# A bound on the number of outstanding indirect DMAs on the Pool queue, in the logit scatter of the preparation phase and the row gathers of the attention phase

A Trainium2 kernel in raw Bass, reviewed for correctness before it was run.

## The reference

~~~python
import numpy as np
import jax
import jax.numpy as jnp
def _softmax(x, axis=-1):
    return jax.nn.softmax(x, axis=axis)
def _gelu(x):
    return jax.nn.gelu(x, approximate=True)
def _silu(x):
    return jax.nn.silu(x)
def _sigmoid(x):
    return jax.nn.sigmoid(x)
def _layernorm(x, axis=-1, eps=1e-05):
    m = jnp.mean(x, axis=axis, keepdims=True)
    v = jnp.var(x, axis=axis, keepdims=True)
    return (x - m) / jnp.sqrt(v + eps)
def _scatter_add(tgt, idx, src, axis=0):
    return tgt.at[idx].add(src)
def _segment_sum(src, seg, n):
    return jax.ops.segment_sum(src, seg, n)
kernel_name = 'mk_gnn_ffn_d1_gnn_r8_624727'
def setup_inputs(seed: int=0):
    np.random.seed(seed)
    _w = jnp.asarray
    def _rec_inputs():
        import jax
        import jax.numpy as jnp
        _gk = jax.random.key(seed)
        x = -0.0003713 + 1 * jax.random.normal(jax.random.fold_in(_gk, 1), (6250, 256), jnp.float32)
        _s = jax.random.randint(jax.random.fold_in(_gk, 2), (100000,), 0, 6250, jnp.int32)
        _d = jax.random.randint(jax.random.fold_in(_gk, 3), (100000,), 0, 6250, jnp.int32)
        _loop = jnp.arange(6250, dtype=jnp.int32)
        src = jnp.concatenate([_s, _d, _loop])
        dst = jnp.concatenate([_d, _s, _loop])
        _o = jnp.argsort(dst, stable=True)
        src = src[_o]
        dst = dst[_o]
        return (x, src, dst)
    x, src, dst = _rec_inputs()
    def _L0_gnn_setup():
        import jax, jax.numpy as jnp
        import numpy as np
        N = 6250
        E = 100000
        IN_DIM = 256
        HID = 64
        HEADS = 4
        NEG_SLOPE = 0.2
        def _gat_forward(x, edge_index, W, att_src, att_dst, bias):
            n = x.shape[0]
            h = (x @ W).reshape(n, HEADS, HID)
            a_src = jnp.einsum('nhf,hf->nh', h, att_src)
            a_dst = jnp.einsum('nhf,hf->nh', h, att_dst)
            loop = jnp.arange(n, dtype=edge_index.dtype)
            src = jnp.concatenate([edge_index[0], loop])
            dst = jnp.concatenate([edge_index[1], loop])
            e = jax.nn.leaky_relu(a_src[src] + a_dst[dst], NEG_SLOPE)
            m = jax.ops.segment_max(e, dst, num_segments=n)
            num = jnp.exp(e - m[dst])
            denom = jax.ops.segment_sum(num, dst, num_segments=n)
            alpha = num / denom[dst]
            msg = alpha[:, :, None] * h[src]
            out = jax.ops.segment_sum(msg, dst, num_segments=n)
            out = out.reshape(n, HEADS * HID) + bias
            return jax.nn.relu(out)
        key = jax.random.key(seed)
        k1, k2, k3, k4, k5, k6 = jax.random.split(key, 6)
        x = jax.random.normal(k1, (N, IN_DIM), dtype=jnp.float32)
        edge_index = jax.random.randint(k2, (2, E), 0, N, dtype=jnp.int64)
        W = jax.random.normal(k3, (IN_DIM, HEADS * HID), dtype=jnp.float32) / np.sqrt(IN_DIM)
        att_src = jax.random.normal(k4, (HEADS, HID), dtype=jnp.float32) / np.sqrt(HID)
        att_dst = jax.random.normal(k5, (HEADS, HID), dtype=jnp.float32) / np.sqrt(HID)
        bias = jnp.zeros((HEADS * HID,), dtype=jnp.float32)
        return {'x': x, 'edge_index': edge_index, 'W': W, 'att_src': att_src, 'att_dst': att_dst, 'bias': bias}
    _L0_gnn_all = _L0_gnn_setup()
    _L0_gnn_in = {k: v for k, v in _L0_gnn_all.items() if k in ('W', 'att_src', 'att_dst', 'bias')}
    del _L0_gnn_all
    def _L0_ffn_setup():
        import jax, jax.numpy as jnp
        import numpy as np
        C = 256
        EPS = 1e-05
        N_ITERS = 30
        def _layernorm(x, w, bias):
            mu = jnp.mean(x, axis=-1, keepdims=True)
            var = jnp.mean(jnp.square(x - mu), axis=-1, keepdims=True)
            return (x - mu) * jax.lax.rsqrt(var + EPS) * w + bias
        key = jax.random.key(seed)
        kx, kw, kb, klw, klb = jax.random.split(key, 5)
        x = jax.random.normal(kx, (8, 256, C), dtype=jnp.float32)
        bound = 1.0 / np.sqrt(C)
        W = jax.random.uniform(kw, (C, C), minval=-bound, maxval=bound, dtype=jnp.float32)
        b = jax.random.uniform(kb, (C,), minval=-bound, maxval=bound, dtype=jnp.float32)
        ln_w = jnp.ones((C,), dtype=jnp.float32)
        ln_b = jnp.zeros((C,), dtype=jnp.float32)
        return {'x': x, 'ln_w': ln_w, 'ln_b': ln_b, 'W': W, 'b': b}
    _L0_ffn_all = _L0_ffn_setup()
    _L0_ffn_in = {k: v for k, v in _L0_ffn_all.items() if k in ('ln_w', 'ln_b', 'W', 'b')}
    del _L0_ffn_all
    return {'x': x, 'src': src, 'dst': dst, 'L0_gnn_W': _L0_gnn_in['W'], 'L0_gnn_att_src': _L0_gnn_in['att_src'], 'L0_gnn_att_dst': _L0_gnn_in['att_dst'], 'L0_gnn_bias': _L0_gnn_in['bias'], 'L0_ffn_ln_w': _L0_ffn_in['ln_w'], 'L0_ffn_ln_b': _L0_ffn_in['ln_b'], 'L0_ffn_W': _L0_ffn_in['W'], 'L0_ffn_b': _L0_ffn_in['b']}
def reference(x, src, dst, L0_gnn_W, L0_gnn_att_src, L0_gnn_att_dst, L0_gnn_bias, L0_ffn_ln_w, L0_ffn_ln_b, L0_ffn_W, L0_ffn_b):
    import jax
    import jax.numpy as jnp
    def _L0_gnn_ref(x, edge_index, W, att_src, att_dst, bias):
        import jax, jax.numpy as jnp
        import numpy as np
        N = 6250
        E = 100000
        IN_DIM = 256
        HID = 64
        HEADS = 4
        NEG_SLOPE = 0.2
        def _gat_forward(x, edge_index, W, att_src, att_dst, bias):
            n = x.shape[0]
            h = (x @ W).reshape(n, HEADS, HID)
            a_src = jnp.einsum('nhf,hf->nh', h, att_src)
            a_dst = jnp.einsum('nhf,hf->nh', h, att_dst)
            loop = jnp.arange(n, dtype=edge_index.dtype)
            src = jnp.concatenate([edge_index[0], loop])
            dst = jnp.concatenate([edge_index[1], loop])
            e = jax.nn.leaky_relu(a_src[src] + a_dst[dst], NEG_SLOPE)
            m = jax.ops.segment_max(e, dst, num_segments=n)
            num = jnp.exp(e - m[dst])
            denom = jax.ops.segment_sum(num, dst, num_segments=n)
            alpha = num / denom[dst]
            msg = alpha[:, :, None] * h[src]
            out = jax.ops.segment_sum(msg, dst, num_segments=n)
            out = out.reshape(n, HEADS * HID) + bias
            return jax.nn.relu(out)
        return _gat_forward(x, edge_index, W, att_src, att_dst, bias)
    def _L0_ffn_ref(x, ln_w, ln_b, W, b):
        import jax, jax.numpy as jnp
        import numpy as np
        C = 256
        EPS = 1e-05
        N_ITERS = 30
        def _layernorm(x, w, bias):
            mu = jnp.mean(x, axis=-1, keepdims=True)
            var = jnp.mean(jnp.square(x - mu), axis=-1, keepdims=True)
            return (x - mu) * jax.lax.rsqrt(var + EPS) * w + bias
        def step(h, _):
            h = h + 0.01 * jnp.tanh(h)
            h = h * jax.nn.sigmoid(h)
            h = _layernorm(h, ln_w, ln_b)
            h = jnp.einsum('bsc,dc->bsd', h, W) + b
            return (h, None)
        x, _ = jax.lax.scan(step, x, None, length=N_ITERS)
        return x
    edge_index = jnp.stack([src, dst])
    x = x + _L0_gnn_ref(_layernorm(x, axis=-1), edge_index, L0_gnn_W, L0_gnn_att_src, L0_gnn_att_dst, L0_gnn_bias)
    x = x + _L0_ffn_ref(_layernorm(x, axis=-1)[None], L0_ffn_ln_w, L0_ffn_ln_b, L0_ffn_W, L0_ffn_b)[0]
    return x
_drawn_inputs = setup_inputs
def setup_inputs(seed=0):
    import zlib
    import numpy as np
    out = dict(_drawn_inputs(seed))
    spreads = {'L0_gnn_bias': (0.0, 0.1), 'L0_ffn_ln_w': (1.0, 0.2), 'L0_ffn_ln_b': (0.0, 0.1)}
    factors = {}
    for name, (base, spread) in spreads.items():
        noise = np.random.default_rng([zlib.crc32(name.encode()), seed]).standard_normal(out[name].shape)
        drawn = base * np.exp(spread * noise) if base else spread * noise
        out[name] = jnp.asarray(drawn.astype(out[name].dtype))
    for name, factor in factors.items():
        out[name] = (out[name] * factor).astype(out[name].dtype)
    return out
~~~

## The kernel before

This version passed the check below.

Parts that the change does not touch are left out, as marked.

~~~python
import concourse.bass as bass
from concourse import mybir
from contextlib import ExitStack
F32 = mybir.dt.float32
I32 = mybir.dt.int32
U32 = mybir.dt.uint32
BF16 = mybir.dt.bfloat16
ALU = mybir.AluOpType
ACT = mybir.ActivationFunctionType
AX = mybir.AxisListType
N, C, H, HID = 6250, 256, 4, 64
E_IN = 206250
P = 128
NT = -(-N // P)
NX = NT + NT % 2
NODES = P * NT
FULL = N // NT
REST = N - FULL * NT
assert FULL == P - 1
HR = HID + 1
SUMS = H * HR
ROW = SUMS + H
T = 13
STEPS = 124
CW = T * STEPS
EPAD = P * CW
E_LAST = E_IN - (P - 1) * CW
assert 0 < E_LAST <= CW
R = 4
TURNS = STEPS // R
assert TURNS * R == STEPS
L = T + 1
SB = 403
NSB = EPAD // SB
assert NSB * SB == EPAD and NSB == 4 * P and CW == 4 * SB
NS = NT + 1
SQ = 10
assert NS % SQ == 0
QT = 7
NQ = NT // QT
assert NQ * QT == NT
NEG = -1.0e30
SLOPE = 0.2
EPS = 1e-5
PAD_DST = 8191
ITERS = 30
CH = 2
NC = NX // CH
U = 5
assert NC % U == 0 and CH == 2
HS = 100.0
class Chain:
    def __init__(self, eng, sem):
        self.eng, self.sem, self.base, self.n, self.reg = eng, sem, 0, 0, 0
    def add(self, ins):
        self.n += 1
        return ins.then_inc(self.sem, 1)
    def mark(self):
        return self.base + self.n
    def wait(self, mark=None):
        self.eng.wait_ge(self.sem, self.reg + (self.mark() if mark is None else mark))
def turns(eng, count, body, chain=None, written=1):
    for i in range(written):
        start = chain.n if chain else 0
        body(i)
    if written == count:
        return
    if chain:
        per = chain.n - start
        chain.base, chain.n = chain.base + chain.n, 0
    with eng.Fori(written, count) as i:
        if chain:
            chain.reg = (i - written) * per
        body(i)
    if chain:
        assert chain.n == per
        chain.base, chain.n, chain.reg = chain.base + per * (count - written), 0, 0
def back(i, u, lag, ring):
    turns_back = (max(lag - u, 0) + ring - 1) // ring
    if isinstance(i, int) and i < turns_back:
        return None
    return i - turns_back, u - lag + turns_back * ring
def schedule(stages, ring):
    def body(i):
        for u in range(ring):
            for stage, lag in stages:
                at = back(i, u, lag, ring)
                if at:
                    stage(*at)
    return body
def drain(stages, ring, steps):
    for extra in range(max(lag for _, lag in stages)):
        for stage, lag in stages:
            if lag > extra:
                k = steps + extra - lag
                stage(k // ring, k % ring)
def part_tiles(b):
    return b * QT, NX if b == NQ - 1 else (b + 1) * QT
def wait_count(eng, sem, count):
    if isinstance(count, int) and count <= 0:
        return
    eng.wait_ge(sem, count)
def node_rows(ap, b):
    t0, t1 = b * QT, (b + 1) * QT
    pieces = []
    for p0, p1 in ((0, FULL // 16 * 16), (FULL // 16 * 16, FULL)):
        pieces.append((p0, p1, t0, t1, ap[p0 * NT:p1 * NT, :].rearrange("(p i) c -> p i c", i=NT)[:, t0:t1, :]))
    n = min(max(REST - t0, 0), QT)
    if n:
        pieces.append((FULL, P, t0, t0 + n, ap[FULL * NT + t0:FULL * NT + t0 + n, :].rearrange("(a i) c -> a i c", a=1)))
    return pieces
def build(nc, x, src, dst, gW, att_src, att_dst, gbias, ln_w, ln_b, fW, fb, out):
    dram = dict(
        srcp=nc.dram_tensor("srcp", (EPAD,), U32).ap(),
        dstp=nc.dram_tensor("dstp", (NSB, SB), I32).ap(),
        haug=nc.dram_tensor("haug", (NODES, ROW), F32).ap(),
        adn=nc.dram_tensor("adn", (NODES, 2 * H), F32).ap(),
        adz=nc.dram_tensor("adz", (EPAD + NODES, H), F32).ap(),
        sums=nc.dram_tensor("sums", (EPAD + 1, ROW), F32).ap(),
    )
    with ExitStack() as ctx:
        sb = lambda name, shape, dt=F32: ctx.enter_context(nc.sbuf_tensor(name, shape, dt))
        sem = lambda name: ctx.enter_context(nc.semaphore(name))
        res = dict(
            ident=sb("ident", [P, P]),
            ones=sb("ones", [P, P]),
            X=sb("X", [P, NX, C]),
            half_neg=sb("half_neg", [P, NX]),
            bst=sb("bst", [P, NX, 6]),
            mv=sb("mv", [P, NX, 2]),
            ve=sb("ve", [P, NX]),
            rstd=sb("rstd", [P, NX]),
            nmr=sb("nmr", [P, NX]),
            adsum=sb("adsum", [P, NT, 2 * H]),
            eself=sb("eself", [P, NT, H]),
            end_idx=sb("end_idx", [P, NT], U32),
            e1_idx=sb("e1_idx", [P, 1], U32),
            maskneg=sb("maskneg", [P, P]),
            tail=sb("tail", [P, ROW]),
            WT=sb("WT", [P, 2, C]),
            b100=sb("b100", [P, C]),
        )
        with ExitStack() as mid:
            sbm = lambda name, shape, dt=F32: mid.enter_context(nc.sbuf_tensor(name, shape, dt))
# ... lines 145 to 148 left out
def prepare(nc, sem, res, dram, x, src, dst, gW, att_src, att_dst, gbias, ln_w, ln_b, fW, fb):
# ... lines 150 to 152 left out
    KEEP, ZC, AD = res["KEEP"], res["ZC"], res["AD"]
    srcp, dstp, haug, adn, adz, sums = (dram[n] for n in ("srcp", "dstp", "haug", "adn", "adz", "sums"))
    RL = 6
    WID = ROW + 2 * H
    ZR = (EPAD + NODES) // P
    assert ZR * P == EPAD + NODES
    with ExitStack() as ctx:
        sb = lambda name, shape, dt=F32: ctx.enter_context(nc.sbuf_tensor(name, shape, dt))
        pb = lambda name: ctx.enter_context(nc.psum_tensor(name, [P, 512], F32))
        D = sb("D", [P, CW], I32)
# ... lines 163 to 181 left out
        JB = 4
# ... lines 183 to 187 left out
        LR = sb("LR", [P, RL, SB], I32)
# ... lines 189 to 193 left out
        W = sb("W", [P, 2, C])
# ... lines 195 to 232 left out
        s_adz0 = sem("s_adz0")
        s_scat = sem("s_scat")
        s_adn = sem("s_adn")
        s_ad0 = sem("s_ad0")
# ... lines 237 to 251 left out
        with nc.Block() as block:
            @block.sync
            def _(sp):
# ... lines 255 to 263 left out
                        sp.dma_start(X[p0:p1, t0:t1, :], rows).then_inc(s_x[b], 16)
                sp.wait_ge(s_zero, 1)
                for q in range(4):
                    sp.dma_start(adz.rearrange("(p c) h -> p (c h)", p=P)[:, q * ZR:(q + 1) * ZR],
                                 raw[:, 0:ZR // 4 + 1, :].rearrange("p c h -> p (c h)")[:, 0:ZR]).then_inc(s_adz0, 16)
                sp.wait_ge(s_pads, 1)
                even = E_IN // P * P
                sp.dma_start(srcp[0:even].rearrange("(p c) -> p c", p=P), src[0:even].rearrange("(p c) -> p c", p=P)).then_inc(s_misc, 16)
                sp.dma_start(srcp[even:E_IN].rearrange("(a c) -> a c", a=1), src[even:E_IN].rearrange("(a c) -> a c", a=1)).then_inc(s_misc, 16)
                sp.dma_start(srcp[E_IN:EPAD].rearrange("(a c) -> a c", a=1), pads[:, :]).then_inc(s_misc, 16)
                sp.dma_start(sums[EPAD:EPAD + 1, :], nullrow[:, :]).then_inc(s_misc, 16)
                for b in range(NQ):
                    sp.wait_ge(s_hrow, (b + 1) * QT)
                    sp.dma_start(haug.rearrange("(p i) c -> p i c", i=NT)[:, b * QT:(b + 1) * QT, :],
                                 hrow[:, b % 2, :, :]).then_inc(s_hst[b % 2], 16)
                sp.wait_ge(s_adsum, NT)
                sp.dma_start(adn.rearrange("(p i) c -> p i c", i=NT), adsum[:, :, :]).then_inc(s_adn, 16)
                sp.wait_ge(s_scat, 16 * NT)
                sp.dma_start(raw[:, :, :], adz[0:EPAD, :].rearrange("(p c) h -> p c h", c=CW)).then_inc(s_raw, 16)
                sp.wait_ge(s_hst[0], 16 * ((NQ + 1) // 2))
                sp.wait_ge(s_hst[1], 16 * (NQ // 2))
                sp.wait_ge(s_misc, 16 * 4)
            @block.scalar
            def _(act):
                act.dma_start(W[:, :, :], gW.rearrange("(k p) n -> p k n", p=P)).then_inc(s_in, 16)
                act.dma_start(attb[:, 0, :], att_src.rearrange("h f -> (h f)").partition_broadcast(P)).then_inc(s_in, 16)
                act.dma_start(attb[:, 1, :], att_dst.rearrange("h f -> (h f)").partition_broadcast(P)).then_inc(s_in, 16)
                act.dma_start(gbb[:, :], gbias.partition_broadcast(P)).then_inc(s_in, 16)
                act.dma_start(fWs[:, :, :], fW.rearrange("(k p) n -> p k n", p=P)).then_inc(s_in, 16)
                act.dma_start(lnwb[:, :], ln_w.partition_broadcast(P)).then_inc(s_in, 16)
                act.dma_start(lnbb[:, :], ln_b.partition_broadcast(P)).then_inc(s_in, 16)
                with nc.allow_non_contiguous_dma(reason="a bias as a column"):
                    act.dma_start(fbc[:, :], fb.rearrange("(k p) -> p k", p=P)).then_inc(s_in, 16)
                def normalise(t):
                    if t >= 2:
                        act.wait_ge(s_xt, t - 1)
                    act.wait_ge(s_rstd, t + 1)
                    nc.scalar.activation(xn[:, t % 2, :], X[:, t, :], ACT.Identity,
                                         scale=rstd[:, t:t + 1], bias=nmr[:, t:t + 1]).then_inc(s_xn, 1)
                def copy_x(t):
                    act.wait_ge(s_xt, t + 1)
                    if t >= 2:
                        act.wait_ge(s_h, t - 1)
                    nc.scalar.activation(xT[:, t % 2, :, :], ps_xt[t % 2][:, 0:C].rearrange("p (k n) -> p k n", k=2),
                                         ACT.Copy).then_inc(s_xtc, 1)
                def copy_logits(t):
                    act.wait_ge(s_hrow, t + 1)
                    nc.scalar.activation(adsum[:, t, :], ps_h[t % 2][:, ROW:WID], ACT.Copy).then_inc(s_adsum, 1)
                for t in range(NT + 2):
                    if t < NT:
                        normalise(t)
                    if 1 <= t < NT + 1:
                        copy_x(t - 1)
                    if t >= 2:
                        copy_logits(t - 2)
            @block.gpsimd
            def _(pool):
                ch = Chain(pool, s_pprep)
                g = nc.gpsimd
                g.memset(D[96:P, E_LAST:CW], PAD_DST).then_inc(s_dpad, 1)
                pool.wait_ge(s_dpad, 1)
                g.iota(iota_i[:, :], pattern=[[1, P]], base=0, channel_multiplier=0)
                g.iota(part_i[:, :], pattern=[[0, 1]], base=0, channel_multiplier=1)
                g.iota(nid_i[:, :], pattern=[[1, NS]], base=0, channel_multiplier=NT)
                g.memset(ones[:, :], 1.0).then_inc(s_iota, 1)
                g.memset(pads[:, :], 0)
                ch.add(g.memset(nullrow[:, :], 0.0))
                ch.wait()
                g.memset(nullrow[:, SUMS:ROW], NEG).then_inc(s_pads, 1)
                ch.add(g.memset(half_neg[:, :], -0.5))
                def find_rows(q):
                    pool.wait_ge(s_cidx, q + 1)
                    if q == 0:
                        pool.wait_ge(s_dstp, 16)
                    for i in range(q * SQ, (q + 1) * SQ):
                        if i >= RL:
                            pool.wait_ge(s_cnt2, i - RL + 1)
                        pool.indirect_dma_start(out=LR[:, i % RL, :], out_offset=None, in_=dstp[:, :],
                                                in_offset=bass.IndirectOffsetOnAxis(ap=cidx[:, i:i + 1], axis=0),
                                                ).then_inc(s_lr[i % RL], 16)
                def roots(b):
                    t0, t1 = b * QT, (b + 1) * QT
                    pool.wait_ge(s_stats, b + 1)
                    ch.wait()
                    ch.add(g.tensor_tensor(rstd[:, t0:t1], ve[:, t0:t1], half_neg[:, t0:t1], ALU.pow))
                    ch.wait()
                    ch.add(g.tensor_tensor(nmr[:, t0:t1], rstd[:, t0:t1], mv[:, t0:t1, 0], ALU.mult))
                    ch.wait()
                    g.tensor_scalar(nmr[:, t0:t1], nmr[:, t0:t1], -1.0, None, ALU.mult).then_inc(s_rstd, t1 - t0)
                find_rows(0)
                roots(0)
                roots(1)
                find_rows(1)
                roots(2)
                roots(3)
                find_rows(2)
                roots(4)
                roots(5)
                find_rows(3)
                roots(6)
                find_rows(4)
                pool.wait_ge(s_adz0, 16 * 4)
                pool.wait_ge(s_begin, 1)
                for t in range(NT):
                    pool.wait_ge(s_adsum, t + 1)
                    pool.indirect_dma_start(out=adz[:, :], out_offset=bass.IndirectOffsetOnAxis(ap=begin_idx[:, t:t + 1], axis=0),
                                            in_=adsum[:, t, 0:H], in_offset=None).then_inc(s_scat, 16)
                pool.wait_ge(s_adn, 16)
                pool.indirect_dma_start(out=ad0[:, :], out_offset=None, in_=adn[:, :],
                                        in_offset=bass.IndirectOffsetOnAxis(ap=first_idx[:, 0:1], axis=0)).then_inc(s_ad0, 16)
            @block.vector
            def _(dve):
                ch = Chain(dve, s_dprep)
                v = nc.vector
                v.memset(X[96:P, REST:NX, :], 0.0)
                v.memset(X[0:96, NT:NX, :], 0.0).then_inc(s_xpad, 1)
                v.memset(raw[:, 0:ZR // 4 + 1, :], 0.0).then_inc(s_zero, 1)
                ch.add(v.memset(W2[:, :, :], 0.0))
                dve.wait_ge(s_iota, 1)
                v.tensor_copy(iota_k[:, :], iota_i[:, :])
                v.tensor_copy(nid[:, :], nid_i[:, :])
                ch.add(v.tensor_copy(part[:, :], part_i[:, :]))
                ch.wait()
                v.tensor_scalar(ident[:, :], iota_k[:, :], part[:, :], None, ALU.is_equal)
                ch.add(v.tensor_scalar(tri[:, :], iota_k[:, :], part[:, :], None, ALU.is_lt))
                dve.wait_ge(s_d, 48)
                v.tensor_copy(first[:, :], D[:, 0:1])
                ch.add(v.tensor_copy(lasts[:, :], D[:, SB - 1:CW:SB]))
                ch.wait()
                for j in range(4):
                    last = v.tensor_scalar(lastd[:, j, :], ident[:, :], lasts[:, j:j + 1], None, ALU.mult)
                last.then_inc(s_lastd, 1)
                v.tensor_copy(first_idx[:, :], first[:, :])
                dve.wait_ge(s_lastbc, 1)
                def count_blocks(q):
                    for i in range(q * SQ, (q + 1) * SQ):
                        if i >= JB:
                            dve.wait_ge(s_cnt1, i - JB + 1)
                        v.tensor_scalar(junk1[:, i % JB, :], ps_last[:, :], nid[:, i:i + 1], 0.0, ALU.is_lt, ALU.add,
                                        accum_out=cnt1[:, i:i + 1]).then_inc(s_cnt1, 1)
                    dve.wait_ge(s_cnt1, (q + 1) * SQ)
                    v.tensor_copy(cidx[:, q * SQ:(q + 1) * SQ], cnt1[:, q * SQ:(q + 1) * SQ]).then_inc(s_cidx, 1)
                def count_edges(q):
                    for i in range(q * SQ, (q + 1) * SQ):
                        dve.wait_ge(s_lr[i % RL], 16 * (i // RL + 1))
                        if i >= JB:
                            dve.wait_ge(s_cnt2, i - JB + 1)
                        v.tensor_scalar(junk2[:, i % JB, :], LR[:, i % RL, :], nid[:, i:i + 1], 0.0, ALU.is_lt, ALU.add,
                                        accum_out=cnt2[:, i:i + 1]).then_inc(s_cnt2, 1)
                def stats(b):
                    t0, t1 = b * QT, (b + 1) * QT
                    dve.wait_ge(s_x[b], 48 if t0 < REST else 32)
                    for t in range(t0, t1):
                        last = v.bn_stats(bst[:, t, :], X[:, t, :])
                    ch.add(last)
                    ch.wait()
                    for t in range(t0, t1):
                        last = v.bn_aggr(mv[:, t, :], bst[:, t, :])
                    ch.add(last)
                    ch.wait()
                    v.tensor_scalar(ve[:, t0:t1], mv[:, t0:t1, 1], EPS, None, ALU.add).then_inc(s_stats, 1)
                def rows(t):
                    b = t // QT
                    dve.wait_ge(s_h, t + 1)
                    if b >= 2 and t % QT == 0:
                        dve.wait_ge(s_hst[b % 2], 16 * (b // 2))
                    v.tensor_tensor(hrow[:, b % 2, t % QT, :], ps_h[t % 2][:, 0:ROW], brow[:, :], ALU.add).then_inc(s_hrow, 1)
                count_blocks(0)
                stats(0)
                stats(1)
                dve.wait_ge(s_in, 16 * 8)
                for k in range(2):
                    for a in range(2):
                        last = v.tensor_tensor(wprod[:, k, a, :], W[:, k, :], attb[:, a, :], ALU.mult)
                ch.add(last)
                ch.wait()
                for k in range(2):
                    for a in range(2):
                        last = v.tensor_reduce(W2[:, k, SUMS + a * H:SUMS + (a + 1) * H],
                                               wprod[:, k, a, :].rearrange("p (h f) -> p h f", h=H),
                                               axis=AX.X, op=ALU.add)
                ch.add(last)
                for k in range(2):
                    v.tensor_copy(W2[:, k, 0:SUMS].rearrange("p (h f) -> p h f", h=H)[:, :, 0:HID],
                                  W[:, k, :].rearrange("p (h f) -> p h f", h=H))
                v.memset(brow[:, 0:SUMS], 1.0)
                ch.add(v.memset(brow[:, SUMS:ROW], 0.0))
                ch.wait()
                v.tensor_copy(brow[:, 0:SUMS].rearrange("p (h f) -> p h f", h=H)[:, :, 0:HID],
                              gbb[:, :].rearrange("p (h f) -> p h f", h=H))
                v.tensor_tensor(W2[:, :, ROW + H:WID], W2[:, :, SUMS:ROW], W2[:, :, ROW:ROW + H],
                                ALU.add).then_inc(s_wf, 1)
                count_edges(0)
                count_blocks(1)
                stats(2)
                stats(3)
                for t in range(0, 4):
                    rows(t)
                count_edges(1)
                count_blocks(2)
                stats(4)
                stats(5)
                for t in range(4, 14):
                    rows(t)
                count_edges(2)
                count_blocks(3)
                stats(6)
                for t in range(14, 24):
                    rows(t)
                count_edges(3)
                count_blocks(4)
# ... lines 475 to 525 left out
                    last = v.tensor_scalar(bdiag[:, k, :], ident[:, :], bcol[:, k:k + 1], HS, ALU.mult, ALU.mult)
                last.then_inc(s_wf, 1)
                dve.wait_ge(s_wt, 1)
                for a in range(2):
                    v.tensor_copy(WT[:, a, :], ps_wt[a][:, 0:C])
                v.tensor_copy(b100[:, :], ps_b[:, 0:C])
                dve.wait_ge(s_raw, 16)
                dve.wait_ge(s_ad0, 16)
                ch.add(v.tensor_copy(raw[:, 0, :], ad0[:, 0:H]))
                ch.wait()
                for h in range(H):
                    v.tensor_tensor_scan(AD[:, h, :], KEEP[:, :], raw[:, :, h], 0.0, ALU.mult, ALU.add)
            @block.tensor
            def _(pe):
                mm = nc.tensor.matmul
                pe.wait_ge(s_lastd, 1)
                pe.wait_ge(s_iota, 1)
                mm(ps_last[:, :], ones[:, :], lastd[:, :, :].rearrange("p j q -> p (j q)"), start=True, stop=True).then_inc(s_lastbc, 1)
                def transposes(t):
                    pe.wait_ge(s_xn, t + 1)
                    if t >= 2:
                        pe.wait_ge(s_xtc, t - 1)
                    for k in range(2):
                        last = nc.tensor.transpose(ps_xt[t % 2][:, k * P:(k + 1) * P], xn[:, t % 2, k * P:(k + 1) * P], ident[:, :])
                    last.then_inc(s_xt, 1)
                def project(t):
                    pe.wait_ge(s_xtc, t + 1)
                    if t >= 2:
                        pe.wait_ge(s_adsum, t - 1)
                    for k in range(2):
                        last = mm(ps_h[t % 2][:, 0:WID], xT[:, t % 2, k, :], W2[:, k, :], start=(k == 0), stop=(k == 1))
                    last.then_inc(s_h, 1)
                pe.wait_ge(s_wf, 1)
                for t in range(NT + 1):
                    if t < NT:
                        transposes(t)
                    if t:
                        project(t - 1)
                pe.wait_ge(s_wf, 2)
                for a in range(2):
                    for k in range(2):
                        nc.tensor.transpose(ps_wt[a][:, k * P:(k + 1) * P], fWr[:, k, a * P:(a + 1) * P], ident[:, :])
                for k in range(2):
                    last = mm(ps_b[:, k * P:(k + 1) * P], ones[:, :], bdiag[:, k, :], start=True, stop=True)
                last.then_inc(s_wt, 1)
def attend(nc, sem, res, dram):
    KEEP, ZC, AD, tail = res["KEEP"], res["ZC"], res["AD"], res["tail"]
    srcp, haug, sums = dram["srcp"], dram["haug"], dram["sums"]
    with ExitStack() as ctx:
        sb = lambda name, shape, dt=F32: ctx.enter_context(nc.sbuf_tensor(name, shape, dt))
        pb = lambda name: ctx.enter_context(nc.psum_tensor(name, [P, 512], F32))
        idx = sb("idx", [P, R, T], U32)
        G = sb("G", [P, R, T, ROW])
        keep = sb("keep", [P, R, T])
        reset = sb("reset", [P, R, H * L + 1])
        z = sb("z", [P, R, H, T])
        lz = sb("lz", [P, R, H * L])
        fw = sb("fw", [P, R, H * L])
        bm = sb("bm", [P, R, H * L])
        el = sb("el", [P, R, H * L])
        decay = sb("decay", [P, R, H])
        carried = sb("carried", [P, 2, SUMS])
        MB = 6
        LEAD = 4
        ps_m = [pb(f"ps_m{i}") for i in range(MB)]
        ps_w = [pb(f"ps_w{i}") for i in range(2)]
        s_g = [sem(f"s_g{u}") for u in range(R)]
        s_idx = [sem(f"s_idx{u}") for u in range(R)]
        s_st = [sem(f"s_st{u}") for u in range(R)]
        s_init = sem("s_init")
        s_keep = sem("s_keep")
        s_el = sem("s_el")
        s_w = sem("s_w")
        s_max = sem("s_max")
        s_carried = sem("s_carried")
        s_sums = sem("s_sums")
        s_datt = sem("s_datt")
        s_tail = sem("s_tail")
        def by_head(ap):
            return ap.rearrange("p (h l) -> p h l", l=L)
        with nc.Block() as block:
            @block.sync
            def _(sp):
                def load_idx(i, u):
                    wait_count(sp, s_g[u], i * (16 * T))
                    sp.nop(nofuse=True)
                    sp.dma_start(idx[:, u, :], srcp.rearrange("(p c) -> p c", c=CW)[:, bass.ds((i * R + u) * T, T)]).then_inc(s_idx[u], 16)
                def store(i, u):
                    k = i * R + u
                    if isinstance(k, int) and k == STEPS - 1:
                        sp.wait_ge(s_max, STEPS)
                        sp.wait_ge(s_sums, STEPS)
                    else:
                        sp.wait_ge(s_carried, k + 2)
                    sp.nop(nofuse=True)
                    sp.dma_start(sums[0:EPAD, :].rearrange("(p c) f -> p c f", c=CW)[:, bass.ds(k * T, T), :],
                                 G[:, u, :, :]).then_inc(s_st[u], 16)
                with nc.allow_non_contiguous_dma(reason="a step's indices of each partition"):
                    stages = [(load_idx, 0), (store, R)]
                    turns(sp, TURNS, schedule(stages, R), written=TURNS)
                    drain(stages, R, STEPS)
                for u in range(R):
                    sp.wait_ge(s_st[u], TURNS * 16)
            @block.gpsimd
            def _(pool):
                def gather(i):
                    for u in range(R):
                        wait_count(pool, s_st[u], i * 16)
                        pool.wait_ge(s_idx[u], (i + 1) * 16)
                        pool.nop(nofuse=True)
                        for t in range(T):
                            pool.indirect_dma_start(
                                out=G[:, u, t, :], out_offset=None, in_=haug[:, :],
                                in_offset=bass.IndirectOffsetOnAxis(ap=idx[:, u, t:t + 1], axis=0),
                            ).then_inc(s_g[u], 16)
                turns(pool, TURNS, gather, written=TURNS)
            @block.scalar
            def _(act):
                def bounds(i, u):
                    k = i * R + u
                    wait_count(act, s_sums, k + 1 - R)
                    act.nop(nofuse=True)
                    nc.scalar.activation(by_head(reset[:, u, 0:H * L])[:, :, 1:L],
                                         ZC[:, bass.ds(k * T, T)].unsqueeze(1).to_broadcast([P, H, T]), ACT.Copy)
                    nc.scalar.activation(keep[:, u, :], KEEP[:, bass.ds(k * T, T)], ACT.Copy).then_inc(s_keep, 1)
                def weights(i, u):
                    act.wait_ge(s_el, i * R + (u + 1))
                    nc.scalar.activation(by_head(lz[:, (u + 1) % R, :])[:, :, 0:1], by_head(bm[:, u, :])[:, :, T:L], ACT.Copy)
                    nc.scalar.activation(ps_w[u % 2][:, 0:H * L], el[:, u, :], ACT.Exp).then_inc(s_w, 1)
                    nc.scalar.activation(decay[:, u, :].unsqueeze(2), by_head(el[:, u, :])[:, :, 0:1], ACT.Exp)
                    nc.scalar.activation(G[:, u, :, SUMS:ROW], by_head(bm[:, u, :])[:, :, 1:L].rearrange("p h t -> p t h"),
                                         ACT.Copy).then_inc(s_max, 1)
                def carry(i, u):
                    k = i * R + u
                    if isinstance(k, int) and k == 0:
                        return
                    act.wait_ge(s_sums, k)
                    act.wait_ge(s_max, k + 1)
                    for h in range(H):
                        last = nc.scalar.activation(carried[:, u % 2, h * HR:(h + 1) * HR], G[:, (u - 1) % R, T - 1, h * HR:(h + 1) * HR],
                                                    ACT.Copy, scale=decay[:, u, h:h + 1])
                    last.then_inc(s_carried, 1)
                act.wait_ge(s_init, 1)
                stages = [(bounds, 0), (weights, 1), (carry, 1)]
                turns(act, TURNS, schedule(stages, R), written=TURNS)
                drain(stages, R, STEPS)
                act.wait_ge(s_sums, STEPS)
                nc.scalar.activation(tail[:, :], G[:, R - 1, T - 1, :], ACT.Copy).then_inc(s_tail, 1)
            @block.vector
            def _(dve):
                ch = Chain(dve, s_datt)
                v = nc.vector
                v.memset(carried[:, 0, :], 0.0).then_inc(s_carried, 1)
                v.memset(reset[:, :, :], NEG)
                v.memset(lz[:, 0, :], NEG).then_inc(s_init, 1)
                dve.wait_ge(s_init, 1)
                def logit_sum(i, u):
                    k = i * R + u
                    dve.wait_ge(s_g[u], (i + 1) * (16 * T))
                    dve.nop(nofuse=True)
                    ch.add(v.tensor_tensor(z[:, u, :, :], G[:, u, :, SUMS:ROW].rearrange("p t h -> p h t"),
                                           AD[:, :, bass.ds(k * T, T)], ALU.add))
                    at["z"] = ch.mark()
                def logit_leaky(i, u):
                    ch.wait(at["z"])
                    ch.add(v.scalar_tensor_tensor(out=by_head(lz[:, u, :])[:, :, 1:L], in0=z[:, u, :, :], scalar=SLOPE,
                                                  in1=z[:, u, :, :], op0=ALU.mult, op1=ALU.max))
                    at["lz"] = ch.mark()
                def max_forward(i, u):
                    k = i * R + u
                    ch.wait(at["lz"])
                    dve.wait_ge(s_keep, k + 1)
                    wait_count(dve, s_w, k)
                    ch.add(v.tensor_tensor_scan(fw[:, u, :], reset[:, u, 0:H * L], lz[:, u, :], NEG, ALU.add, ALU.max))
                    at["fw"] = ch.mark()
                def max_backward(i, u):
                    ch.wait(at["fw"])
                    ch.add(v.tensor_tensor_scan(bm[:, u, :][:, ::-1], reset[:, u, 1:H * L + 1][:, ::-1], fw[:, u, :][:, ::-1],
                                                NEG, ALU.add, ALU.max))
                    at["bm"] = ch.mark()
                def below_max(i, u):
                    ch.wait(at["bm"])
                    v.tensor_tensor(el[:, u, :], lz[:, u, :], bm[:, u, :], ALU.subtract).then_inc(s_el, 1)
                def message(t):
                    def one(i, u):
                        if t == 0:
                            dve.wait_ge(s_w, i * R + (u + 1))
                        elif t == LEAD - 1:
                            wait_count(dve, s_sums, i * R + u)
                        w = by_head(ps_w[u % 2][:, 0:H * L])[:, :, 1 + t:2 + t].to_broadcast([P, H, HR])
                        ch.add(v.tensor_tensor(ps_m[(u * T + t) % MB][:, 0:SUMS].rearrange("p (h f) -> p h f", h=H),
                                               G[:, u, t, 0:SUMS].rearrange("p (h f) -> p h f", h=H), w, ALU.mult))
                        at["m", t] = ch.mark()
                    return one
                def add(t):
                    def one(i, u):
                        k = i * R + u
                        if t == 0:
                            dve.wait_ge(s_carried, k + 1)
                            ch.wait(at["m", 0])
                            before = carried[:, u % 2, :]
                        else:
                            ch.wait(max(at["m", t], at["s", t - 1]))
                            before = G[:, u, t - 1, 0:SUMS]
                        ins = v.scalar_tensor_tensor(out=G[:, u, t, 0:SUMS], in0=before, scalar=keep[:, u, t:t + 1],
                                                     in1=ps_m[(u * T + t) % MB][:, 0:SUMS], op0=ALU.mult, op1=ALU.add)
                        if t == T - 1:
                            ins.then_inc(s_sums, 1)
                        else:
                            ch.add(ins)
                            at["s", t] = ch.mark()
                    return one
                at = {}
                logits = {3: logit_sum, 4: logit_leaky, 5: max_forward, 6: max_backward, 7: below_max}
                stages = [(message(t), 1) for t in range(LEAD)]
                for t in range(T):
                    stages.append((add(t), 1))
# ... lines 743 to 748 left out
def scan_ffn(nc, sem, res, dram, out):
# ... lines 750 to 753 left out
    with ExitStack() as ctx:
        sb = lambda name, shape, dt=F32: ctx.enter_context(nc.sbuf_tensor(name, shape, dt))
        pb = lambda name: ctx.enter_context(nc.psum_tensor(name, [P, 512], F32))
# ... lines 757 to 768 left out
        S = sb("S", [P, 2, QT, ROW])
# ... lines 770 to 784 left out
        XB = [0, 1, 2, 0, 1]
        XD = [2, 2, 5, 3, 3]
# ... lines 787 to 819 left out
        TURNS_F = NC // U
        ALL = ITERS * NC
# ... lines 822 to 831 left out
        with nc.Block() as block:
# ... lines 833 to 955 left out
            def _(dve):
# ... lines 957 to 1061 left out
                AHEAD = 3
# ... lines 1063 to 1128 left out
def kernel(x, src, dst, L0_gnn_W, L0_gnn_att_src, L0_gnn_att_dst, L0_gnn_bias,
# ... lines 1130 to 1141 left out
    args = [nc.dram_tensor(n, a.shape, mybir.dt.from_np(a.dtype), kind="ExternalInput").ap() for n, a in arrays.items()]
    out = nc.dram_tensor("out", (N, C), F32, kind="ExternalOutput").ap()
# ... lines 1144 to 1146 left out
~~~

## The change

The change sets a limit of `IN_FLIGHT = 4` outstanding indirect DMAs on the GpSimd queue for the logit scatter and for the row gathers. In `prepare`, each scatter into `adz` from the fifth on first waits until the scatter four places earlier has completed. In `attend`, a helper `landed(i, u, t)` maps the gather four places back to its ring slot and its count on `s_g`, across step and turn boundaries, and waits for it. Data flow, buffers and the consumers' waits stay as they were.

~~~diff
--- before.py
+++ after.py
@@ -29,8 +29,9 @@
 R = 4
 TURNS = STEPS // R
 assert TURNS * R == STEPS
 L = T + 1
+IN_FLIGHT = 4
 SB = 403
 NSB = EPAD // SB
 assert NSB * SB == EPAD and NSB == 4 * P and CW == 4 * SB
 NS = NT + 1
@@ -365,8 +366,10 @@
                 pool.wait_ge(s_adz0, 16 * 4)
                 pool.wait_ge(s_begin, 1)
                 for t in range(NT):
                     pool.wait_ge(s_adsum, t + 1)
+                    if t >= IN_FLIGHT:
+                        pool.wait_ge(s_scat, 16 * (t - IN_FLIGHT + 1))
                     pool.indirect_dma_start(out=adz[:, :], out_offset=bass.IndirectOffsetOnAxis(ap=begin_idx[:, t:t + 1], axis=0),
                                             in_=adsum[:, t, 0:H], in_offset=None).then_inc(s_scat, 16)
                 pool.wait_ge(s_adn, 16)
                 pool.indirect_dma_start(out=ad0[:, :], out_offset=None, in_=adn[:, :],
@@ -627,14 +630,19 @@
                 for u in range(R):
                     sp.wait_ge(s_st[u], TURNS * 16)
             @block.gpsimd
             def _(pool):
+                def landed(i, u, t):
+                    k, c = divmod((i * R + u) * T + t - IN_FLIGHT, T)
+                    if k >= 0:
+                        pool.wait_ge(s_g[k % R], (k // R) * (16 * T) + 16 * (c + 1))
                 def gather(i):
                     for u in range(R):
                         wait_count(pool, s_st[u], i * 16)
                         pool.wait_ge(s_idx[u], (i + 1) * 16)
                         pool.nop(nofuse=True)
                         for t in range(T):
+                            landed(i, u, t)
                             pool.indirect_dma_start(
                                 out=G[:, u, t, :], out_offset=None, in_=haug[:, :],
                                 in_offset=bass.IndirectOffsetOnAxis(ap=idx[:, u, t:t + 1], axis=0),
                             ).then_inc(s_g[u], 16)
~~~

## The check

The check is the build for the chip, then a run in the instruction-level simulator with its race detector on. The run must end, and the outputs must be finite and agree with the reference within bounds. The ways it can end:

A. it passes
B. a data race: two accesses to the same memory (SBUF, PSUM or DRAM) that nothing orders, a PSUM bank conflict among them
C. a semaphore race: a wait that different increments can meet, or an increment or clear that is not ordered with a wait and can change what the wait sees
D. deadlock or hang: instructions wait on each other for ever, whether the build finds the cycle, the simulator stops, or the run times out
E. NaN or inf turns up in an output or on the way
F. wrong values: finite, but they differ from the reference by more than the check allows
G. a read of memory that was never written or still holds another tile's data, or an access out of bounds
H. the build refuses the kernel: no space, an operand or instruction that the hardware rules do not allow, or a check of the builder such as low-precision accumulation
I. the chip stops the program with an error

## The review, before the run

The change adds only waits on the Pool engine, so no ordering that existed before is lost. What can break is the new waits themselves: liveness, arithmetic, and what each count proves.

**Liveness.** In `prepare`, scatter t waits for `16 * (t - IN_FLIGHT + 1)` after t scatters were issued, which can supply 16t. At t = 4 it asks 16 of 64, and at t = 48 it asks 720 of 768. In `attend`, the gather with number n = (i·R+u)·13+t waits for n−4, which was issued earlier on the same engine. Neither wait needs another engine to move, so there is no cycle.

**Index arithmetic.** For n = 0..3, `divmod` gives k = −1 and `if k >= 0` skips the wait. For n = 4 it gives k = 0, c = 0: `s_g[0]` ≥ 16. For n = 13 it gives c = 9: `s_g[0]` ≥ 160. For n = 52 (i = 1, u = 0, t = 0) it gives k = 3, c = 9: `s_g[3]` ≥ 160. The base `(k // R) * (16 * T)` matches 208 increments per turn of a slot. `written=TURNS` unrolls the loop, so `i` is always an integer.

**Buffers.** The next gather into `G[:, u]` still waits for `s_st[u]` and `s_idx[u]`. DVE still waits for the whole step, `(i + 1) * (16 * T)`. `load_idx` still waits for all 13 reads of a slot's indices. The load of `raw` still waits for `16 * NT`. Shapes, dtypes, PSUM use and numerics are untouched.

**What a count proves.** Before the change, every visible wait on a DMA semaphore was either for the full total of what had been issued, or on a semaphore with one DMA in flight. Examples are `s_lr[i % RL]`, `s_hst[b % 2]`, `s_adz0` at 16·4, and `s_scat` at 16·NT. The new waits are at intermediate totals while several DMAs share the semaphore.

At t = 4 in `prepare`, scatters 0 to 3 may all be in flight, each worth 16 on `s_scat`. The wait is for 16. Scatter 0 can meet it, but so can scatter 1, 2 or 3, or four increments from each.

The Trainium skill, "DMA: Bandwidth & Descriptors", says that DMAs through one engine or queue are not ordered in completion. It also says that with two in flight on one semaphore, a threshold can pass before the earlier one has landed; it asks for a semaphore per in-flight slot. All 45 new scatter waits have this form.

In `attend`, the wait at n = 4 is `s_g[0]` ≥ 16 with gathers 0 to 3 all on `s_g[0]`. Only c = 12 is exact, because 208 per turn is the slot's total and nothing newer is on that semaphore. That is 123 of the 1608 waits; the other 1485 are ambiguous.

The values come out right either way. No consumer relies on a single scatter or gather having landed, and the final waits use totals. As a throttle by amount it works; as proof that a particular DMA landed it does not. A detector that judges semaphores on their own would still reject it. A detector that takes one Pool queue as completing in order would accept it, and that is the main route to a pass.

**Least trusted place:** `pool.wait_ge(s_scat, 16 * (t - IN_FLIGHT + 1))`, reached first, at t = 4. The same pattern follows in `landed`.

Chances: A 0.36, B 0.02, C 0.56, D 0.02, E 0.005, F 0.01, G 0.005, H 0.01, I 0.01.

Forecast: C

## The result

The version failed with a semaphore race.

~~~text
SemaphoreRace: Pool (I-789) waits for semaphore $129 s_scat >= 16, which can be met by Pool (I-773) (incremented it to 16) and also by Pool (I-785) (incremented it to 64): on hardware the wait may pass after either.
~~~

## The repair

A later version passed the same check. Against the failing version:

~~~diff
--- before.py
+++ after.py
@@ -24,19 +24,19 @@
 STEPS = 124
 CW = T * STEPS
 EPAD = P * CW
 E_LAST = E_IN - (P - 1) * CW
 assert 0 < E_LAST <= CW
 R = 4
 TURNS = STEPS // R
 assert TURNS * R == STEPS
 L = T + 1
-IN_FLIGHT = 4
+FLY = 4
 SB = 403
 NSB = EPAD // SB
 assert NSB * SB == EPAD and NSB == 4 * P and CW == 4 * SB
 NS = NT + 1
 SQ = 10
 assert NS % SQ == 0
 QT = 7
 NQ = NT // QT
 assert NQ * QT == NT
@@ -226,19 +226,19 @@
         s_misc = sem("s_misc")
         s_lastd = sem("s_lastd")
         s_lastbc = sem("s_lastbc")
         s_cidx = sem("s_cidx")
         s_lr = [sem(f"s_lr{i}") for i in range(RL)]
         s_cnt1 = sem("s_cnt1")
         s_cnt2 = sem("s_cnt2")
         s_begin = sem("s_begin")
         s_adz0 = sem("s_adz0")
-        s_scat = sem("s_scat")
+        s_scat = [sem(f"s_scat{q}") for q in range(FLY)]
         s_adn = sem("s_adn")
         s_ad0 = sem("s_ad0")
         s_raw = sem("s_raw")
         s_fill = sem("s_fill")
         s_stats = sem("s_stats")
         s_rstd = sem("s_rstd")
         s_xn = sem("s_xn")
         s_xt = sem("s_xt")
         s_xtc = sem("s_xtc")
@@ -273,19 +273,20 @@
                 sp.dma_start(srcp[even:E_IN].rearrange("(a c) -> a c", a=1), src[even:E_IN].rearrange("(a c) -> a c", a=1)).then_inc(s_misc, 16)
                 sp.dma_start(srcp[E_IN:EPAD].rearrange("(a c) -> a c", a=1), pads[:, :]).then_inc(s_misc, 16)
                 sp.dma_start(sums[EPAD:EPAD + 1, :], nullrow[:, :]).then_inc(s_misc, 16)
                 for b in range(NQ):
                     sp.wait_ge(s_hrow, (b + 1) * QT)
                     sp.dma_start(haug.rearrange("(p i) c -> p i c", i=NT)[:, b * QT:(b + 1) * QT, :],
                                  hrow[:, b % 2, :, :]).then_inc(s_hst[b % 2], 16)
                 sp.wait_ge(s_adsum, NT)
                 sp.dma_start(adn.rearrange("(p i) c -> p i c", i=NT), adsum[:, :, :]).then_inc(s_adn, 16)
-                sp.wait_ge(s_scat, 16 * NT)
+                for q in range(FLY):
+                    sp.wait_ge(s_scat[q], 16 * ((NT - q + FLY - 1) // FLY))
                 sp.dma_start(raw[:, :, :], adz[0:EPAD, :].rearrange("(p c) h -> p c h", c=CW)).then_inc(s_raw, 16)
                 sp.wait_ge(s_hst[0], 16 * ((NQ + 1) // 2))
                 sp.wait_ge(s_hst[1], 16 * (NQ // 2))
                 sp.wait_ge(s_misc, 16 * 4)
             @block.scalar
             def _(act):
                 act.dma_start(W[:, :, :], gW.rearrange("(k p) n -> p k n", p=P)).then_inc(s_in, 16)
                 act.dma_start(attb[:, 0, :], att_src.rearrange("h f -> (h f)").partition_broadcast(P)).then_inc(s_in, 16)
                 act.dma_start(attb[:, 1, :], att_dst.rearrange("h f -> (h f)").partition_broadcast(P)).then_inc(s_in, 16)
@@ -361,22 +362,21 @@
                 roots(4)
                 roots(5)
                 find_rows(3)
                 roots(6)
                 find_rows(4)
                 pool.wait_ge(s_adz0, 16 * 4)
                 pool.wait_ge(s_begin, 1)
                 for t in range(NT):
                     pool.wait_ge(s_adsum, t + 1)
-                    if t >= IN_FLIGHT:
-                        pool.wait_ge(s_scat, 16 * (t - IN_FLIGHT + 1))
+                    wait_count(pool, s_scat[t % FLY], 16 * (t // FLY))
                     pool.indirect_dma_start(out=adz[:, :], out_offset=bass.IndirectOffsetOnAxis(ap=begin_idx[:, t:t + 1], axis=0),
-                                            in_=adsum[:, t, 0:H], in_offset=None).then_inc(s_scat, 16)
+                                            in_=adsum[:, t, 0:H], in_offset=None).then_inc(s_scat[t % FLY], 16)
                 pool.wait_ge(s_adn, 16)
                 pool.indirect_dma_start(out=ad0[:, :], out_offset=None, in_=adn[:, :],
                                         in_offset=bass.IndirectOffsetOnAxis(ap=first_idx[:, 0:1], axis=0)).then_inc(s_ad0, 16)
             @block.vector
             def _(dve):
                 ch = Chain(dve, s_dprep)
                 v = nc.vector
                 v.memset(X[96:P, REST:NX, :], 0.0)
                 v.memset(X[0:96, NT:NX, :], 0.0).then_inc(s_xpad, 1)
@@ -586,37 +586,42 @@
         fw = sb("fw", [P, R, H * L])
         bm = sb("bm", [P, R, H * L])
         el = sb("el", [P, R, H * L])
         decay = sb("decay", [P, R, H])
         carried = sb("carried", [P, 2, SUMS])
         MB = 6
         LEAD = 4
         ps_m = [pb(f"ps_m{i}") for i in range(MB)]
         ps_w = [pb(f"ps_w{i}") for i in range(2)]
-        s_g = [sem(f"s_g{u}") for u in range(R)]
+        s_g = [sem(f"s_g{q}") for q in range(FLY)]
         s_idx = [sem(f"s_idx{u}") for u in range(R)]
         s_st = [sem(f"s_st{u}") for u in range(R)]
         s_init = sem("s_init")
         s_keep = sem("s_keep")
         s_el = sem("s_el")
         s_w = sem("s_w")
         s_max = sem("s_max")
         s_carried = sem("s_carried")
         s_sums = sem("s_sums")
         s_datt = sem("s_datt")
         s_tail = sem("s_tail")
         def by_head(ap):
             return ap.rearrange("p (h l) -> p h l", l=L)
+        def gathered(eng, k):
+            for q in range(FLY):
+                eng.wait_ge(s_g[q], 16 * (((k + 1) * T - q + FLY - 1) // FLY))
         with nc.Block() as block:
             @block.sync
             def _(sp):
                 def load_idx(i, u):
-                    wait_count(sp, s_g[u], i * (16 * T))
+                    k = i * R + u
+                    if k >= R:
+                        gathered(sp, k - R)
                     sp.nop(nofuse=True)
                     sp.dma_start(idx[:, u, :], srcp.rearrange("(p c) -> p c", c=CW)[:, bass.ds((i * R + u) * T, T)]).then_inc(s_idx[u], 16)
                 def store(i, u):
                     k = i * R + u
                     if isinstance(k, int) and k == STEPS - 1:
                         sp.wait_ge(s_max, STEPS)
                         sp.wait_ge(s_sums, STEPS)
                     else:
                         sp.wait_ge(s_carried, k + 2)
@@ -625,33 +630,30 @@
                                  G[:, u, :, :]).then_inc(s_st[u], 16)
                 with nc.allow_non_contiguous_dma(reason="a step's indices of each partition"):
                     stages = [(load_idx, 0), (store, R)]
                     turns(sp, TURNS, schedule(stages, R), written=TURNS)
                     drain(stages, R, STEPS)
                 for u in range(R):
                     sp.wait_ge(s_st[u], TURNS * 16)
             @block.gpsimd
             def _(pool):
-                def landed(i, u, t):
-                    k, c = divmod((i * R + u) * T + t - IN_FLIGHT, T)
-                    if k >= 0:
-                        pool.wait_ge(s_g[k % R], (k // R) * (16 * T) + 16 * (c + 1))
                 def gather(i):
                     for u in range(R):
                         wait_count(pool, s_st[u], i * 16)
                         pool.wait_ge(s_idx[u], (i + 1) * 16)
                         pool.nop(nofuse=True)
                         for t in range(T):
-                            landed(i, u, t)
+                            n = (i * R + u) * T + t
+                            wait_count(pool, s_g[n % FLY], 16 * (n // FLY))
                             pool.indirect_dma_start(
                                 out=G[:, u, t, :], out_offset=None, in_=haug[:, :],
                                 in_offset=bass.IndirectOffsetOnAxis(ap=idx[:, u, t:t + 1], axis=0),
-                            ).then_inc(s_g[u], 16)
+                            ).then_inc(s_g[n % FLY], 16)
                 turns(pool, TURNS, gather, written=TURNS)
             @block.scalar
             def _(act):
                 def bounds(i, u):
                     k = i * R + u
                     wait_count(act, s_sums, k + 1 - R)
                     act.nop(nofuse=True)
                     nc.scalar.activation(by_head(reset[:, u, 0:H * L])[:, :, 1:L],
                                          ZC[:, bass.ds(k * T, T)].unsqueeze(1).to_broadcast([P, H, T]), ACT.Copy)
@@ -683,19 +685,19 @@
             def _(dve):
                 ch = Chain(dve, s_datt)
                 v = nc.vector
                 v.memset(carried[:, 0, :], 0.0).then_inc(s_carried, 1)
                 v.memset(reset[:, :, :], NEG)
                 v.memset(lz[:, 0, :], NEG).then_inc(s_init, 1)
                 dve.wait_ge(s_init, 1)
                 def logit_sum(i, u):
                     k = i * R + u
-                    dve.wait_ge(s_g[u], (i + 1) * (16 * T))
+                    gathered(dve, k)
                     dve.nop(nofuse=True)
                     ch.add(v.tensor_tensor(z[:, u, :, :], G[:, u, :, SUMS:ROW].rearrange("p t h -> p h t"),
                                            AD[:, :, bass.ds(k * T, T)], ALU.add))
                     at["z"] = ch.mark()
                 def logit_leaky(i, u):
                     ch.wait(at["z"])
                     ch.add(v.scalar_tensor_tensor(out=by_head(lz[:, u, :])[:, :, 1:L], in0=z[:, u, :, :], scalar=SLOPE,
                                                   in1=z[:, u, :, :], op0=ALU.mult, op1=ALU.max))
                     at["lz"] = ch.mark()
~~~

## Which parts matter

Each of these was run through the same check:

- the repair without its part at lines 648 to 692 (from `).then_inc(s_g[u], 16)`) of the failing version: failed with a semaphore race ("SemaphoreRace: Pool (I-3137) waits for semaphore $151 s_g0 >= 16, which can be met by Pool (I-3125) (incremented it to 16) and also by Pool (I-3134) (incremented it to 64): on hardware the wait may pass after either.")

## Why

**The fault.** The failing version puts a partial-count wait on a semaphore that several outstanding DMAs share. The first case is in `prepare`:

`pool.wait_ge(s_scat, 16 * (t - IN_FLIGHT + 1))`

Every scatter ends in `.then_inc(s_scat, 16)`. At t = 4 the wait asks for 16. Scatters 0 to 3 have been issued, none has been waited for, and together they can bring `s_scat` to 64. The wait is meant to show that scatter 0 has completed, but any of the four can supply the 16.

The tool message says this. Only the t = 4 wait has threshold 16 on `s_scat`, so I-789 is that wait. I-773 "incremented it to 16" and I-785 "incremented it to 64", the first and the fourth multiple of 16 that four scatters can produce. The checker does not treat one Pool queue as completing in issue order.

**The same fault in `attend`.** At gather n = 4, `landed` waits for `s_g[0]` at 16 while gathers 0 to 3 all increment `s_g[0]`.

The partial run shows this case. It keeps the repaired scatter and waits on `s_g[n % FLY]`, but leaves `.then_inc(s_g[u], 16)` and the old DVE wait in place. Its report is no longer about `s_scat`. It is `s_g0` >= 16, met at 16 and at 64. Up to n = 4 the waits and increments are those of the failing version. Changing only the wait is not enough: the increments must go to the same rotating semaphore.

**What the repair does.** In each of the two phases it uses four semaphores and gives transfer n number `n % FLY`:

- Scatter t waits for `16 * (t // FLY)` on `s_scat[t % FLY]`. That is everything issued on that semaphore so far, so at most one scatter per semaphore is outstanding.
- Gather n does the same with `s_g[n % FLY]` and increments that semaphore.
- SP's wait before loading `raw` becomes four waits of 13, 12, 12 and 12 scatters, which make NT = 49.
- `gathered` does this for all gathers up to the end of step k. For k = 0 it waits for 4, 3, 3 and 3 gathers, which make 13. A later gather cannot blur these counts: n = 16 is issued only after `s_g[0]` has reached 64.

This is a cure and not a silencing. Each threshold on `s_scat` and `s_g` can now be met only by the completion of the one DMA that brings its semaphore to that count, and the bound of four outstanding is kept.

The changes in `load_idx` and `logit_sum` follow from the new numbering, since a step's gathers are now spread over all four semaphores. The rename of `IN_FLIGHT` to `FLY` has nothing to do with the fault. Dropping the throttle also passes: that is the version before the change.

**Not settled.** No run took out the scatter part or the `load_idx` part alone. Why the tool names the increment to 64 and not the one to 32 is not shown, and neither is whether the outputs of the failing version would have agreed with the reference.

## On a chip

The skill page "DMA: Bandwidth & Descriptors" reports this form on trn2: with two DMAs in flight on one semaphore, a wait can pass before the earlier DMA has fully landed. In the code printed, the consumers wait for full totals (`16 * NT`, `(i + 1) * (16 * T)`), so wrong values are not expected; what would fail is the limit, since a fifth DMA could be issued while all four earlier ones are still incomplete. Whether anything on the chip depends on that limit is not shown.

## The review in hindsight

The review was right, and named the line the tool stopped on: `pool.wait_ge(s_scat, 16 * (t - IN_FLIGHT + 1))` at t = 4.

The deciding step was to stop asking whether the threshold is reachable and ask who can supply it: "Scatter 0 can meet it, but so can scatter 1, 2 or 3". It also set the new waits beside the existing ones, which were full totals or had one DMA in flight, as with `s_lr[i % RL]`. That showed that the change brought in a new kind of wait.

It found that `landed` has the same fault, with the n = 4 example that the partial run later reported on `s_g0`. It kept correctness of values apart from correctness of the semaphore, so sound final totals did not lead it to a pass. The chance it left for a checker that assumes in-order Pool completion is answered by the message. No real flaw stands out; its statement that the values come out right was not run.

## What to carry to other kernels

When a change adds a limit on outstanding DMAs, list for each new wait every DMA that can be issued on that semaphore before the threshold is reached. If their increments can exceed the threshold, the wait does not identify one of them, even on a single queue. Give each place in flight its own semaphore, and wait there for the full amount issued so far. Move the increments and every consumer's count along with the waits: the partial run that changed the gather's wait without its increment failed in the same way.
